# A change to a kernel

A Trainium2 kernel in raw Bass. Each change is traced through the code before it is run; then its result is given, and at the end why.

## The inputs

The reference program's inputs, by name, type and shape:

~~~text
x: float32 [12500, 64]
src: int32 [400000]
dst: int32 [400000]
edge_attr_64: float32 [400000, 64]
L0_gnn_W_lin: float32 [64, 64]
L0_gnn_b_lin: float32 [64]
L0_gnn_W1_agg: float32 [64, 16]
L0_gnn_W1_root: float32 [64, 16]
L0_gnn_b1: float32 [16]
L0_gnn_W2_agg: float32 [16, 64]
L0_gnn_W2_root: float32 [16, 64]
L0_gnn_b2: float32 [64]
L1_gnn_Wn: float32 [64, 64]
L1_gnn_bn: float32 [64]
L1_gnn_We1: float32 [64, 64]
L1_gnn_be1: float32 [64]
L1_gnn_We2: float32 [64, 64]
L1_gnn_be2: float32 [64]
L1_gnn_Wc: float32 [64, 64]
L1_gnn_bc: float32 [64]
L1_gnn_Wp: float32 [64, 64]
L1_gnn_bp: float32 [64]
~~~

## The kernel

This version passes the check below. Parts that the changes do not touch are left out, as marked.

~~~python
import concourse.bass as bass
import concourse.mybir as mybir
from contextlib import ExitStack
F32 = mybir.dt.float32
F32R = mybir.dt.float32r
I32 = mybir.dt.int32
BF16 = mybir.dt.bfloat16
F16 = mybir.dt.float16
ALU = mybir.AluOpType
ACT = mybir.ActivationFunctionType
AX = mybir.AxisListType
P = 128
V = 12500
E = 400000
F = 64
H = 16
LOG2 = 0.6931471805599453
EPS = 1e-5
SLOTS = 25
EB = P * SLOTS
NB = E // EB
# ... lines 22 to 25 left out
WIN = 128
NW = -(-V // WIN)
VP = NW * WIN
# ... lines 29 to 43 stand in the diff
SIZE = (3, 2, 3, 2)
SEL = sum(SIZE)
NGR = len(SIZE)
AT = (0, 3, 5, 8)
BANK0 = (0, 3, 0, 3)
HI2 = 4
HI1 = 25
SPAN = HI2 * P
PICK = HI1 * H
# ... lines 53 to 59 stand in the diff
        def sb(name, shape, dt=F32):
            return ctx.enter_context(nc.sbuf_tensor(name, shape, dt))
        def pb(name, shape):
            return ctx.enter_context(nc.psum_tensor(name, shape, F32))
        def sem(name):
            return ctx.enter_context(nc.semaphore(name))
        p1_table = nc.dram_tensor("p1_table", (VN, ROW0), BF16).ap()
        h1_table = nc.dram_tensor("h1_table", (VN, ROW0), BF16).ap()
# ... lines 68 to 74 stand in the diff
        ident = sb("ident", [P, P])
        iota_i = sb("iota_i", [P, P], I32)
        iota_row = sb("iota_row", [P, WIN])
        win_base_i = sb("win_base_i", [P, NW + 1], I32)
# ... lines 79 to 81 left out
        ones_row = sb("ones_row", [1, P])
        ones_blk = sb("ones_blk", [F, P])
        ones_all = sb("ones_all", [NB, P])
        base_diag = sb("base_diag", [NB, NB])
        w_linT = sb("w_linT", [F, F])
# ... lines 87 to 93 stand in the diff
        w2_diag = sb("w2_diag", [CQ * (H + 1), CQ * F])
        wn_2 = sb("wn_2", [P, P])
        bn_all = sb("bn_all", [P, F])
        bp_all = sb("bp_all", [P, F])
        wc = sb("wc", [F, F])
        wp_2 = sb("wp_2", [P, F])
# ... lines 100 to 104 left out
        c_bc = sb("c_bc", [P, 1])
        n_bc = sb("n_bc", [P, 1])
        bc_off = sb("bc_off", [P, 1])
# ... lines 108 to 111 left out
        dst_f = sb("dst_f", [P, NB, SLOTS])
# ... lines 113 to 122 left out
        rows = [big[:, u, :].rearrange("p (j f) -> p j f", f=F) for u in range(2)]
        msgs = [big[:, u // 2, :].bitcast(BF16)[:, u % 2 * SLOTS * ROW0:(u % 2 + 1) * SLOTS * ROW0]
                .rearrange("p (j f) -> p j f", f=ROW0) for u in range(4)]
        hot0 = [hot[h][:, :, :].rearrange("p j w -> p (j w)").bitcast(BF16)[:, 0:(b - a) * WIN]
                .rearrange("p (j w) -> p j w", w=WIN) for h, (a, b) in enumerate(HALVES)]
# ... lines 128 to 134 left out
        acc = sb("acc", [F, ACC])
        x1 = sb("x1", [P, NQ, F])
        root = sb("root", [P, NQ, H])
        h1_deg = sb("h1_deg", [P, NQ, H + 1])
        h1_degT = sb("h1_degT", [CQ * (H + 1), NPACK * P])
        deg = sb("deg", [P, NQ])
        inv_deg = sb("inv_deg", [P, NQ])
        mid = ExitStack()
        split_sb = mid.enter_context(nc.sbuf_tensor("split_sb", [P, HI1 * HI2, 2 * H], F32R))
        banks = pb("banks", [P, 8 * 512])
# ... lines 145 to 150 stand in the diff
        small = sem("small")
        sel_src_in = sem("sel_src_in")
        sel_digits = sem("sel_digits")
# ... lines 154 to 160 left out
        a_x_in = [sem(f"a_x_in{k}") for k in range(4)]
        a_w_psum = sem("a_w_psum")
        a_w = sem("a_w")
        a_psum = sem("a_psum")
        a_tab = sem("a_tab")
        a_root = sem("a_root")
        a_p1 = sem("a_p1")
        a_store = sem("a_store")
        x_in = sem("x_in")
        loads = [(w_linT[:, :], W_linT), (w1_both[:, 0:H], W1_agg), (w1_both[:, H:2 * H], W1_root), (c_lin[:, :], b_lin),
                 (r_b1[:, :], b1), (we2[:, :], We2T), (r_be2[:, :], be2),
                 (c_be1[0:F, :], be1), (c_be1[F:P, :], be1), (c_bc[0:F, :], bc), (c_bc[F:P, :], bc),
                 (w2_parts[:, :], W2_parts), (w2_diag[:, :], W2_diag), (wc[:, :], WcT),
                 (wp_2[0:F, :], WpT), (wp_2[F:P, :], WpT),
                 (bn_all[:, :], bn.to_broadcast([P, F])), (bp_all[:, :], bp.to_broadcast([P, F]))]
# ... lines 176 to 201 stand in the diff
        sel_p_i = big[:, 1, 0:SB].bitcast(I32)
        sel_digit = [hot[d][:, :, :].rearrange("p j w -> p (j w)")[:, 0:SB].rearrange("p (j n) -> p j n", n=NB)
                     for d in range(2)]
        assert SB <= SLOTS * F
        tiles = ExitStack()
        dst_ext = tiles.enter_context(nc.sbuf_tensor("dst_ext", [P, 2, NB], F32))
# ... lines 208 to 235 stand in the diff
                pool.memset(upto[:, :], 1.0)
                pool.memset(ones_row[:, :], 1.0)
                pool.memset(ones_blk[:, :], 1.0)
                pool.memset(ones_all[:, :], 1.0)
# ... lines 240 to 245 stand in the diff
                pool.wait_ge(iotas, 1)
                pool.affine_select(out=ident[:, :], in_=ident[:, :], compare_op=ALU.not_equal, fill=1.0,
                                   base=0, pattern=[[-1, P]], channel_multiplier=1)
                pool.affine_select(out=upto[:, :], in_=upto[:, :], compare_op=ALU.is_ge, fill=0.0,
                                   base=0, pattern=[[1, P]], channel_multiplier=-1)
                pool.memset(add_parts[:, :], 0.0)
                pool.memset(tab[:, :, ONES:LO], 1.0)
                pool.drain().then_inc(iotas, 1)
                pool.wait_ge(iotas, 2)
                pool.memset(others_f, -BIG)
                pool.drain()
# ... lines 257 to 265 left out
                pool.drain()
                pool.affine_select(out=others_f, in_=others_f, compare_op=ALU.not_equal,
# ... lines 268 to 286 stand in the diff
                    last = act.copy(sel_row[:, k * P:k * P + w], bank[k // 4][0:NB, 0:w])
# ... lines 288 to 310 stand in the diff
                for k in range(2 * SEL):
                    last = pe.transpose(bank[k // 4][0:NB, (k % 4) * P:(k % 4 + 1) * P],
                                        sel_digit[k // SEL][:, k % SEL, :], ident[:, :])
                last.then_inc(sel_turned, 1)
                pe.wait_ge(small, 1)
                for k in range(2):
                    last = pe.transpose(bank[5][0:NB, k * P:(k + 1) * P], dst_ext[:, k, :], ident[:, :])
                last.then_inc(ext_psum, 1)
# ... lines 319 to 328 left out
            def _(dve):
                dve.wait_ge(iotas, 1)
                dve.tensor_copy(iota_row[:, :], iota_i[:, :])
# ... lines 332 to 386 stand in the diff
                dve.drain()
                dve.tensor_copy(win_lo[:, :], ext_t[:, 0:1])
                dve.tensor_tensor(win_hi[:, :], ext_t[:, 1:2], ext_t[:, 0:1], ALU.subtract)
# ... lines 390 to 397 left out
                dve.tensor_scalar(win_n[:, :], win_n[:, :], 1.0, None, ALU.add).then_inc(ext_sb, 1)
# ... lines 399 to 416 left out
        def pick_phase(tag, table, buf, hots, tiles):
# ... lines 418 to 423 left out
            hi_hot = [tiles.enter_context(nc.sbuf_tensor(f"{tag}_hi_hot{gr}", [P, SIZE[gr] * P], F32R)) for gr in range(NGR)]
# ... lines 425 to 444 left out
            with nc.Block() as block:
# ... lines 446 to 486 left out
                def _(act):
                    def low_hots(gr, n, turn, u):
# ... lines 489 to 499 left out
                        act.activation(low_hot[gr][:, :, :], off, ACT.Relu, bias=1.0,
                                       scale=-1.0).then_inc(low_made, 1)
# ... lines 502 to 633 left out
        def gate_phase(tag, table, buf, hots, tiles):
# ... lines 635 to 668 left out
            with nc.Block() as block:
# ... lines 670 to 776 left out
                def _(dve):
# ... lines 778 to 787 left out
                    def second_values(n):
                        for q in range(NG):
                            cs, w = cols_of(q)
                            dve.wait_ge(z2_psum, NG * n + q + 1)
                            dve.tensor_tensor(gate_e[:, cs], pZ[q][:, 0:w], be2_wide[:, 0:w],
                                              ALU.add).then_inc(u_made, 1)
# ... lines 794 to 799 left out
                    def make_hot(h, n, window, used):
# ... lines 801 to 803 left out
                        dve.scalar_tensor_tensor(
# ... lines 805 to 807 left out
                            ALU.subtract, ALU.is_equal).then_inc(hot_made[h], 1)
                    def add_up(n, g, u, values_ahead=True):
                        since, to, first = windows(dve, n, True)
                        dve.wait_ge(gathered[u], 16 * SLOTS * (g + 1))
                        dve.sem_inc(waited, 1)
                        dve.drain()
                        h = big[:, u, :]
                        dve.scalar_tensor_tensor(h, gate_e[:, 0:SLOTS * F], -LOG2, h, ALU.add,
                                                 ALU.mult).then_inc(gated, 1)
# ... lines 817 to 821 left out
                        with dve.Fori(since, to) as visit:
# ... lines 823 to 832 left out
                            a_w = acc[0:F, bass.ds(start, WIN)]
                            dve.tensor_tensor(a_w, a_w, sums[0:F, 0:WIN], ALU.add).then_inc(acc_added, 1)
# ... lines 835 to 853 left out
        b_psum = sem("b_psum")
        b_pre = sem("b_pre")
        b_h = sem("b_h")
        b_tab = sem("b_tab")
# ... lines 858 to 861 left out
        tiles = ExitStack()
        tab, top, low = table_tiles(tiles, "b", BCUT[1])
        mean = tiles.enter_context(nc.sbuf_tensor("mean", [P, BCUT[1], H], F32))
# ... lines 865 to 870 stand in the diff
                for c in range(NBC):
                    for q in range(BCUT[c], BCUT[c + 1]):
                        at = (q - BCUT[c]) * (H + 1)
                        last = pe.matmul(bank[c][:, at:at + H + 1], window(q), add_parts[:, :], start=True, stop=True)
                    last.then_inc(b_psum, 1)
                pe.wait_ge(b_hd, NBC)
                for k in range(NPACK):
                    last = pe.transpose(bank[4 + k // 4][0:CQ * (H + 1), k % 4 * P:(k % 4 + 1) * P],
                                        h1_deg[:, k * CQ:(k + 1) * CQ, :].rearrange("p q c -> p (q c)"), ident[:, :])
                last.then_inc(b_hdT_psum, 1)
            @block.vector
            def _(dve):
                def pre(c):
                    a, b = BCUT[c], BCUT[c + 1]
                    ps = bank[c][:, 0:(b - a) * (H + 1)].rearrange("p (q c) -> p q c", c=H + 1)
                    dve.wait_ge(b_psum, c + 1)
# ... lines 887 to 890 left out
                    dve.tensor_tensor(mean[:, 0:b - a, :], ps[:, :, 0:H],
                                      inv_deg[:, a:b].unsqueeze(2).to_broadcast([P, b - a, H]), ALU.mult)
                    dve.drain()
                    dve.tensor_tensor(root[:, a:b, :], mean[:, 0:b - a, :], root[:, a:b, :], ALU.add).then_inc(b_pre, 1)
                for c in range(NBC + 1):
                    if c < NBC:
# ... lines 897 to 909 stand in the diff
                    act.copy(h1_degT[:, k * P:k * P + w], bank[4 + k // 4][0:CQ * (H + 1), 0:w])
            @block.gpsimd
            def _(pool):
                pool.memset(tab[:, :, ONES:LO], 1.0).then_inc(b_ones, 1)
                for c in range(NBC):
                    a, b = BCUT[c], BCUT[c + 1]
                    pool.wait_ge(b_h, c + 1)
# ... lines 917 to 924 stand in the diff
                for c in range(NBC):
                    a, b = BCUT[c], BCUT[c + 1]
                    sp.wait_ge(b_tab, c + 1)
                    sp.dma_start(h1_v[:, a:b, :], tab[:, a:b, :]).then_inc(b_store, 16)
                sp.wait_ge(b_store, 16 * NBC)
# ... lines 930 to 933 left out
        c_psum = sem("c_psum")
# ... lines 935 to 949 left out
        var = sb("var", [P, NQ])
        rstd = sb("rstd", [P, NQ])
        sq = [sb(f"sq{b}", [P, CQ, F]) for b in range(2)]
        tiles = ExitStack()
        tanh_t = [tiles.enter_context(nc.sbuf_tensor(f"tanh{b}", [P, CQ, F], F32)) for b in range(3)]
        x1T = [tiles.enter_context(nc.sbuf_tensor(f"x1T{b}", [P, GQ * F], F32)) for b in range(2)]
        hn_o = [tiles.enter_context(nc.sbuf_tensor(f"hn_o{b}", [P, GQ, F], F32)) for b in range(2)]
        def pack(t, k):
            return t[:, k * CQ:(k + 1) * CQ, :]
# ... lines 959 to 964 left out
        def center(dve, k, made):
# ... lines 966 to 970 left out
            dve.tensor_tensor(y, y, per_node(st_mean, 0, CQ), ALU.subtract).then_inc(made, 1)
        with nc.Block() as block:
            @block.tensor
            def _(pe):
                for k in range(NPACK):
# ... lines 976 to 979 left out
                    for i in range(CQ):
                        last = pe.matmul(o[:, i * F:(i + 1) * F], window(k * CQ + i), w2_parts[:, :], start=False,
                                         stop=(i == CQ - 1))
                    last.then_inc(c_psum, 1)
                def turn(g):
# ... lines 985 to 988 left out
                    for i in range(0, b - a, 2):
                        last = pe.transpose(bank[3 + g % 2][:, i * F:(i + 2) * F],
                                            x1[:, a + i:a + i + 2, :].rearrange("p q f -> p (q f)"), ident[:, :])
                    last.then_inc(f_xT_psum, 1)
                def products(g):
# ... lines 994 to 997 left out
                    for i in range(0, b - a, 2):
                        last = pe.matmul(bank[5 + g % 2][:, i * F:(i + 2) * F], x1T[g % 2][:, i * F:(i + 2) * F],
                                         wn_2[:, :], start=True, stop=True)
                    last.then_inc(f_hn_psum, 1)
# ... lines 1002 to 1007 left out
            def _(dve):
                dve.wait_ge(x_in, 16)
                def scale(k):
                    dve.wait_ge(c_psum, k + 1)
                    if k >= 3:
                        dve.wait_ge(c_y, k - 2)
                    dve.tensor_tensor(tanh_t[k % 3][:, :, :], by_node(bank[k % 3], CQ),
                                      per_node(inv_deg, k * CQ, (k + 1) * CQ), ALU.mult).then_inc(c_scaled, 1)
                def variance(k):
                    dve.wait_ge(c_sq, k + 1)
                    dve.tensor_reduce(var[:, k * CQ:(k + 1) * CQ], sq[k % 2][:, :, :], AX.X, ALU.add).then_inc(c_var, 1)
# ... lines 1019 to 1028 left out
                dve.tensor_scalar(var[:, :], var[:, :], 1.0 / F, EPS, ALU.mult, ALU.add).then_inc(c_var, 1)
                dve.wait_ge(f_rstd, 1)
                def evac(g):
# ... lines 1032 to 1035 left out
                    dve.tensor_tensor(hn_o[g % 2][:, 0:b - a, :], by_node(bank[5 + g % 2], b - a),
                                      bn_all[:, :].unsqueeze(1).to_broadcast([P, b - a, F]), ALU.add).then_inc(f_out, 1)
                for g in range(NGQ + 2):
                    if g < NGQ:
                        a, b = group(g)
                        dve.tensor_tensor(x1[:, a:b, :], x1[:, a:b, :], per_node(rstd, a, b), ALU.mult).then_inc(f_x1, 1)
# ... lines 1042 to 1044 left out
            def _(act):
                for k in range(NPACK + 3):
                    if k < NPACK:
# ... lines 1048 to 1053 stand in the diff
                            act.wait_ge(c_var, k - 4)
                        act.activation(sq[(k - 3) % 2][:, :, :], pack(x1, k - 3), ACT.Square).then_inc(c_sq, 1)
                act.wait_ge(c_var, NPACK + 1)
                act.activation(rstd[:, :], var[:, :], ACT.Ln)
                act.drain()
                act.activation(rstd[:, :], rstd[:, :], ACT.Exp, scale=-0.5).then_inc(f_rstd, 1)
                for g in range(NGQ):
# ... lines 1061 to 1064 left out
                    act.copy(x1T[g % 2][:, 0:(b - a) * F], bank[3 + g % 2][:, 0:(b - a) * F]).then_inc(f_xT, 1)
            @block.gpsimd
            def _(pool):
                pool.wait_ge(x_in, 16)
# ... lines 1069 to 1077 stand in the diff
                    pool.wait_ge(f_xT_psum, g + 1)
                    pool.tensor_tensor(x1[:, a:b, :], x1[:, a:b, :],
                                       bp_all[:, :].unsqueeze(1).to_broadcast([P, b - a, F]), ALU.add)
# ... lines 1081 to 1094 left out
        d_s = sem("d_s")
        d_o_psum = sem("d_o_psum")
        d_y = sem("d_y")
        d_mid = sem("d_mid")
        d_sq = sem("d_sq")
        d_var = sem("d_var")
# ... lines 1101 to 1168 stand in the diff
                    dve.drain()
                    center(dve, k, d_mid)
                def variance(k):
                    v = var[:, k * CQ:(k + 1) * CQ]
                    dve.wait_ge(d_sq, k + 1)
# ... lines 1174 to 1184 stand in the diff
                    pool.wait_ge(d_rstd, k + 1)
                    if k >= 2:
                        pool.wait_ge(d_store[k % 2], 16 * (k // 2))
                    pool.tensor_tensor(out_o[k % 2][:, :, :], pack(x1, k), per_node(rstd, k * CQ, (k + 1) * CQ),
                                       ALU.mult).then_inc(d_out, 1)
            @block.sync
            def _(sp):
                for k in range(NPACK):
                    sp.wait_ge(d_out, k + 1)
# ... lines 1194 to 1200 stand in the diff
           L1_gnn_be2, L1_gnn_Wc, L1_gnn_bc, L1_gnn_Wp, L1_gnn_bp):
    import numpy as np
    import concourse.bacc as bacc
    from concourse.bass_utils import run_bass_kernel_spmd
    def col(a):
        return np.asarray(a).reshape(-1, 1)
    def row(a):
        return np.asarray(a).reshape(1, -1)
    def turned(a):
# ... lines 1210 to 1216 stand in the diff
    w2a, w2r = np.asarray(L0_gnn_W2_agg), np.asarray(L0_gnn_W2_root)
    w2_parts = np.concatenate([w2a, w2a, np.zeros_like(w2a), w2a])
    w2_diag = np.zeros((CQ * (H + 1), CQ * F), np.float32)
# ... lines 1220 to 1226 stand in the diff
    nc = bacc.Bacc("TRN2", target_bir_lowering=False, num_devices=1)
    arrays, args = {}, []
    for name, value in zip(_INS, values):
        a = np.ascontiguousarray(value)
# ... lines 1231 to 1236 left out
~~~

## The check

Each version is built for the chip and then run in the instruction-level simulator with its race detector on. The run must end, and the outputs must be finite and agree with the reference within bounds. A version can fail by a data race, a semaphore race, a deadlock, NaN or inf, wrong values, a read of memory that it has not written, or a refusal by the build. The simulator fills memory that was never written with NaN and refuses most reads of bytes that still belong to an earlier tile.

## Change 1, to the kernel above

~~~diff
--- before.py
+++ after.py
@@ -29,15 +29,18 @@
 ACC = V - 1 + WIN
 NQ = NW
 VN = P * NQ
-XCUT = (0, 25, 50, 74, NQ)
-ACUT = (0, 64, NQ)
+NPAIR = NQ // 2
+XCUT = (0, 8, 24, 40, NPAIR)
+ACUT = (0, 24, NPAIR)
 BCUT = (0, 30, 60, 90, NQ)
 CQ = 7
 NPACK = NQ // CQ
 GQ = 8
 NGQ = -(-NQ // GQ)
 HALF = VN // 2
-DCUT = tuple(range(0, HALF, 512)) + (HALF,)
+DQ = 7
+ND = NQ // DQ
+DN = DQ * F
 assert NB * EB == E and VN <= ACC and NPACK * CQ == NQ
 ROW0 = 4 * H
 HI, MID, ONES, LO = 0, H, 2 * H, 3 * H
@@ -53,7 +56,7 @@
 TOP12 = -4096
 BIG = 2.0 ** 126
 assert HI1 * HI2 >= NW and PICK <= 512
-def gnn_kernel(nc, x, xw, src, dst, edge_t, W_linT, b_lin, W1_agg, W1_root, b1, W2_parts, W2_diag, WnT, bn, We1T, be1,
+def gnn_kernel(nc, x, xw, src, src_sel, dst_all, edge_t, W_linT, b_lin, W1_agg, W1_root, b1, W2_parts, W2_diag, WnT, bn, We1T, be1,
                We2T, be2, WcT, bc, WpT, bp, out):
     ctx = ExitStack()
     with ctx:
@@ -68,7 +71,6 @@
         hn_table = nc.dram_tensor("hn_table", (VN, F), F32).ap()
         sel_dram = nc.dram_tensor("sel_dram", (NB, 2 * SEL * P), F16).ap()
         src_v = src.rearrange("(n p j) -> n p j", p=P, j=SLOTS)
-        dst_v = dst.rearrange("(n p j) -> p n j", p=P, j=SLOTS)
         def nodes(t):
             return t.rearrange("(p q) c -> p q c", q=NQ)
         x_v, out_v, p1_v, h1_v, hn_v = nodes(x), nodes(out), nodes(p1_table), nodes(h1_table), nodes(hn_table)
@@ -87,7 +89,8 @@
         w1_both = sb("w1_both", [F, 2 * H])
         c_lin = sb("c_lin", [F, 1])
         r_b1 = sb("r_b1", [1, H])
-        w1_all = sb("w1_all", [F, 2 * H])
+        w1_pair = sb("w1_pair", [P, 4 * H])
+        zero_col = sb("zero_col", [F, 1])
         bias_1 = sb("bias_1", [1, 2 * H])
         bias_wide = sb("bias_wide", [1, 16, 2 * H])
         w2_parts = sb("w2_parts", [ROW0, F])
@@ -145,6 +148,7 @@
         bank = [banks[:, i * 512:(i + 1) * 512] for i in range(8)]
         waited = sem("waited")
         weights_in = sem("weights_in")
+        first_in = sem("first_in")
         dst_in = sem("dst_in")
         iotas = sem("iotas")
         consts = sem("consts")
@@ -176,26 +180,27 @@
         corners = [(we1_2[0:F, 0:F], We1T), (we1_2[F:P, F:P], We1T),
                    (we2_2[0:F, 0:F], We2T), (we2_2[F:P, F:P], We2T),
                    (wn_2[0:F, 0:F], WnT), (wn_2[F:P, F:P], WnT)]
-        ALL_IN = 16 * (len(loads) + len(corners))
+        FIRST = 5
+        ALL_IN = 16 * (len(loads) - FIRST + len(corners))
         def table_tiles(tiles, tag, most):
             tab = tiles.enter_context(nc.sbuf_tensor(f"{tag}_tab", [P, NQ, ROW0], BF16))
             top = tiles.enter_context(nc.sbuf_tensor(f"{tag}_top", [P, most, H], I32))
             low = tiles.enter_context(nc.sbuf_tensor(f"{tag}_low", [P, most, H], F32))
             return tab, top, low
-        def table_rows(dve, v, a, b, made):
-            top_i, low_n = top[:, 0:b - a, :], low[:, 0:b - a, :]
+        def table_rows(dve, v, rows, split, top_i, low_n, made):
+            def part(at):
+                return rows[..., at:at + H]
             dve.drain()
-            dve.tensor_copy(tab[:, a:b, HI:HI + H], v)
+            dve.tensor_copy(part(HI), v)
             dve.tensor_single_scalar(top_i, v.bitcast(I32), TOP12, ALU.bitwise_and)
             dve.drain()
-            dve.tensor_tensor(low_n, v, tab[:, a:b, HI:HI + H], ALU.subtract)
-            dve.tensor_copy(split_sb[:, a:b, 0:H], top_i.bitcast(F32))
+            dve.tensor_tensor(low_n, v, part(HI), ALU.subtract)
+            dve.tensor_copy(split[..., 0:H], top_i.bitcast(F32))
             dve.drain()
-            dve.tensor_copy(tab[:, a:b, MID:MID + H], low_n)
-            dve.tensor_tensor(split_sb[:, a:b, H:2 * H], v, top_i.bitcast(F32), ALU.subtract)
+            dve.tensor_copy(part(MID), low_n)
+            dve.tensor_tensor(split[..., H:2 * H], v, top_i.bitcast(F32), ALU.subtract)
             dve.drain()
-            dve.tensor_tensor(tab[:, a:b, LO:LO + H], low_n, tab[:, a:b, MID:MID + H],
-                              ALU.subtract).then_inc(made, 1)
+            dve.tensor_tensor(part(LO), low_n, part(MID), ALU.subtract).then_inc(made, 1)
         SB = SEL * NB
         sel_src_i = big[:, 0, 0:SB].bitcast(I32)
         sel_src = sel_src_i.rearrange("p (n j) -> p n j", j=SEL)
@@ -208,28 +213,39 @@
         sel_row = tiles.enter_context(nc.sbuf_tensor("sel_row", [NB, 2 * SEL * P], F16))
         sel_q = tiles.enter_context(nc.sbuf_tensor("sel_q", [P, SEL, NB], F32))
         sel_a_i = tiles.enter_context(nc.sbuf_tensor("sel_a_i", [P, SEL, NB], I32))
-        tab, top, low = table_tiles(tiles, "a", ACUT[1])
+        tab, top, low = table_tiles(tiles, "a", 2 * (NPAIR - ACUT[1]))
         p1_n = tiles.enter_context(nc.sbuf_tensor("p1_n", [P, NQ, H], F32))
-        x_w = acc[:, 0:VN]
-        a_out = banks[:, 0:NQ * 2 * H].rearrange("p (q c) -> p q c", c=2 * H)
+        x_w = x1[:, :, :].rearrange("p q f -> p (q f)")
+        a_out = banks[:, 0:NQ * 2 * H].rearrange("p (i w c) -> p w i c", w=2, c=2 * H)
+        def halves(t):
+            return t.rearrange("p (w i) c -> p w i c", w=2)
         with nc.Block() as block:
             @block.sync
             def _(sp):
                 for k in range(4):
                     sp.dma_start(x_w[:, XCUT[k] * P:XCUT[k + 1] * P], xw[:, XCUT[k] * P:XCUT[k + 1] * P]
                                  ).then_inc(a_x_in[k], 16)
-                    if k == 0:
-                        sp.dma_start(dst_f[:, :, :].bitcast(I32), dst_v).then_inc(dst_in, 16)
-                sp.dma_start(sel_src, src.rearrange("(n p j) -> p n j", p=P, j=SLOTS)
-                             [:, :, SLOTS - SEL:]).then_inc(sel_src_in, 16)
+                    if k == 1:
+                        sp.dma_start(sel_src_i, src_sel).then_inc(sel_src_in, 16)
+                    if k == 2:
+                        sp.dma_start(dst_f[:, :, :].rearrange("p n j -> p (n j)").bitcast(I32), dst_all
+                                     ).then_inc(dst_in, 16)
+                for tile, dram in loads[FIRST:]:
+                    sp.dma_start(tile, dram).then_inc(weights_in, 16)
+                sp.wait_ge(iotas, 1)
+                for tile, dram in corners:
+                    sp.dma_start(tile, dram).then_inc(weights_in, 16)
                 for c in range(2):
                     sp.wait_ge(a_tab, c + 1)
-                    sp.dma_start(p1_v[:, ACUT[c]:ACUT[c + 1], :], tab[:, ACUT[c]:ACUT[c + 1], :]).then_inc(a_store, 16)
+                    for w in range(2):
+                        a, b = w * NPAIR + ACUT[c], w * NPAIR + ACUT[c + 1]
+                        sp.dma_start(p1_v[:, a:b, :], tab[:, a:b, :]).then_inc(a_store, 16)
+                sp.wait_ge(a_psum, 7)
                 sp.dma_start(x1[:, :, :], x_v).then_inc(x_in, 16)
                 sp.wait_ge(sel_rows, 1)
                 sp.dma_start(sel_dram, sel_row[:, :]).then_inc(sel_out, 16)
                 sp.wait_ge(sel_out, 16)
-                sp.wait_ge(a_store, 32)
+                sp.wait_ge(a_store, 64)
             @block.gpsimd
             def _(pool):
                 pool.memset(ident[:, :], 0.0)
@@ -240,6 +256,8 @@
                 pool.memset(we1_2[:, :], 0.0)
                 pool.memset(we2_2[:, :], 0.0)
                 pool.memset(wn_2[:, :], 0.0)
+                pool.memset(w1_pair[:, :], 0.0)
+                pool.memset(zero_col[:, :], 0.0)
                 pool.iota(node_off_i[:, :], pattern=[[-P, HI2]], base=0, channel_multiplier=-1)
                 pool.iota(iota_i[:, :], pattern=[[1, WIN]], base=0, channel_multiplier=0)
                 pool.iota(win_base_i[:, :], pattern=[[WIN, NW + 1]], base=0, channel_multiplier=0).then_inc(iotas, 1)
@@ -268,19 +286,17 @@
                                    fill=0.0, base=0, pattern=[[-1, HI1], [0, H]],
                                    channel_multiplier=1).then_inc(consts, 1)
                 pool.drain()
-                pool.wait_ge(a_psum, 7)
-                pool.memset(acc[:, :], 0.0)
             @block.scalar
             def _(act):
-                for tile, dram in loads:
-                    act.dma_start(tile, dram).then_inc(weights_in, 16)
+                for tile, dram in loads[0:FIRST]:
+                    act.dma_start(tile, dram).then_inc(first_in, 16)
                 act.wait_ge(iotas, 1)
-                for tile, dram in corners:
-                    act.dma_start(tile, dram).then_inc(weights_in, 16)
+                act.copy(acc[:, :], zero_col[:, :].to_broadcast([F, ACC]))
                 for c in range(2):
-                    act.wait_ge(a_psum, (4, 7)[c])
-                    act.copy(p1_n[:, ACUT[c]:ACUT[c + 1], :], a_out[:, ACUT[c]:ACUT[c + 1], 0:H]).then_inc(a_p1, 1)
-                    act.copy(root[:, ACUT[c]:ACUT[c + 1], :], a_out[:, ACUT[c]:ACUT[c + 1], H:2 * H]).then_inc(a_root, 1)
+                    a, b = ACUT[c], ACUT[c + 1]
+                    act.wait_ge(a_psum, (3, 7)[c])
+                    act.copy(halves(p1_n[:, :, :])[:, :, a:b, :], a_out[:, :, a:b, 0:H]).then_inc(a_p1, 1)
+                    act.copy(halves(root[:, :, :])[:, :, a:b, :], a_out[:, :, a:b, H:2 * H]).then_inc(a_root, 1)
                 act.wait_ge(sel_turned, 1)
                 for k in range(0, 2 * SEL, 4):
                     w = min(4, 2 * SEL - k) * P
@@ -288,23 +304,24 @@
                 last.then_inc(sel_rows, 1)
             @block.tensor
             def _(pe):
-                pe.wait_ge(consts, 1)
-                pe.wait_ge(weights_in, ALL_IN)
-                pe.matmul(bank[7][0:F, 0:2 * H], w_linT[:, :], w1_both[:, :], start=True, stop=True)
+                pe.wait_ge(first_in, 16 * FIRST)
+                for w in range(2):
+                    pe.matmul(bank[7][w * F:(w + 1) * F, 0:2 * H], w_linT[:, :], w1_both[:, :], start=True, stop=True)
                 pe.matmul(bank[7][0:1, 2 * H:4 * H], c_lin[:, :], w1_both[:, :], start=True,
                           stop=True).then_inc(a_w_psum, 1)
                 pe.wait_ge(a_w, 1)
                 for b in range(7):
-                    n = min(16, NQ - 16 * b)
-                    for k in range(4):
-                        if XCUT[k] < 16 * b + n and (b == 0 or XCUT[k] >= 16 * b - 1):
-                            pe.wait_ge(a_x_in[k], 16)
-                    pe.matmul(bank[b][:, 0:n * 2 * H], ones_row[:, :], bias_wide[:, 0:n, :], start=True, stop=False)
+                    n = min(8, NPAIR - 8 * b)
+                    if 8 * b in XCUT:
+                        pe.wait_ge(a_x_in[XCUT.index(8 * b)], 16)
+                    pe.matmul(bank[b][:, 0:n * 4 * H], ones_row[:, :], bias_wide[:, 0:2 * n, :], start=True, stop=False)
                     for i in range(n):
-                        q = 16 * b + i
-                        last = pe.matmul(bank[b][:, i * 2 * H:(i + 1) * 2 * H], x_w[:, q * P:(q + 1) * P],
-                                         w1_all[:, :], start=False, stop=(i == n - 1))
+                        k = 8 * b + i
+                        last = pe.matmul(bank[b][:, i * 4 * H:(i + 1) * 4 * H], x_w[:, k * P:(k + 1) * P],
+                                         w1_pair[:, :], start=False, stop=(i == n - 1))
                     last.then_inc(a_psum, 1)
+                pe.wait_ge(consts, 1)
+                pe.wait_ge(weights_in, ALL_IN)
                 pe.wait_ge(a_tab, 2)
                 pe.wait_ge(a_root, 2)
                 pe.wait_ge(sel_digits, 1)
@@ -332,55 +349,63 @@
                 dve.tensor_copy(win_base[:, :], win_base_i[:, :])
                 dve.tensor_copy(node_off[:, :], node_off_i[:, :])
                 dve.tensor_scalar(hi_key[:, :], node_off_i[:, 0:1], -1.0, None, ALU.mult)
-                dve.wait_ge(dst_in, 16)
-                dve.tensor_copy(dst_f[:, :, :], dst_f[:, :, :].bitcast(I32))
-                dve.drain()
-                dve.tensor_reduce(dst_ext[:, 0, :], dst_f[:, :, :], AX.X, ALU.min)
-                dve.tensor_reduce(dst_ext[:, 1, :], dst_f[:, :, :], AX.X, ALU.max).then_inc(small, 1)
-                dve.wait_ge(weights_in, ALL_IN)
+                dve.wait_ge(iotas, 2)
+                dve.wait_ge(a_w_psum, 1)
+                for w in range(2):
+                    dve.tensor_copy(w1_pair[w * F:(w + 1) * F, w * 2 * H:(w + 1) * 2 * H],
+                                    bank[7][w * F:(w + 1) * F, 0:2 * H])
+                dve.tensor_copy(bias_1[:, 0:H], bank[7][0:1, 2 * H:3 * H])
+                dve.tensor_tensor(bias_1[:, H:2 * H], bank[7][0:1, 3 * H:4 * H], r_b1[:, :], ALU.add)
+                dve.drain()
+                dve.tensor_copy(bias_wide[:, :, :], bias_1[:, :].unsqueeze(1).to_broadcast([1, 16, 2 * H])).then_inc(a_w, 1)
                 dve.wait_ge(consts, 1)
                 dve.tensor_copy(others[:, :, :], others_f)
                 dve.tensor_scalar(split_sb[:, NQ:, :].rearrange("p a c -> p (a c)"), others_f[:, 0:4, :]
                                   .rearrange("p a f -> p (a f)"), 0.0, None, ALU.mult)
-                dve.wait_ge(a_w_psum, 1)
-                dve.tensor_copy(w1_all[:, :], bank[7][0:F, 0:2 * H])
-                dve.tensor_copy(bias_1[:, 0:H], bank[7][0:1, 2 * H:3 * H])
-                dve.tensor_tensor(bias_1[:, H:2 * H], bank[7][0:1, 3 * H:4 * H], r_b1[:, :], ALU.add)
-                dve.drain()
-                dve.tensor_copy(bias_wide[:, :, :], bias_1[:, :].unsqueeze(1).to_broadcast([1, 16, 2 * H])).then_inc(a_w, 1)
+                dve.wait_ge(sel_src_in, 16)
+                src_n = sel_src_i.rearrange("p (j n) -> p j n", n=NB)
+                dve.tensor_single_scalar(sel_p_i, sel_src_i, 1, ALU.arith_shift_right)
+                dve.drain()
+                dve.tensor_single_scalar(sel_p_i, sel_p_i, 2675, ALU.mult)
+                dve.drain()
+                dve.tensor_single_scalar(sel_p_i, sel_p_i, 17, ALU.arith_shift_right)
+                dve.tensor_copy(sel_q[:, :, :], src_n)
+                dve.drain()
+                dve.tensor_copy(sel_digit[0], sel_p_i.rearrange("p (j n) -> p j n", n=NB))
+                dve.drain()
+                dve.scalar_tensor_tensor(sel_q[:, :, :], sel_digit[0], -float(NQ), sel_q[:, :, :], ALU.mult, ALU.add)
+                dve.drain()
+                dve.tensor_copy(sel_a_i[:, :, :], sel_q[:, :, :])
+                dve.drain()
+                dve.tensor_single_scalar(sel_a_i[:, :, :], sel_a_i[:, :, :], HI2.bit_length() - 1, ALU.arith_shift_right)
+                dve.drain()
+                dve.tensor_copy(sel_digit[1], sel_a_i[:, :, :])
+                dve.drain()
+                dve.scalar_tensor_tensor(sel_q[:, :, :], sel_digit[1], -float(HI2), sel_q[:, :, :], ALU.mult, ALU.add)
+                dve.drain()
+                dve.scalar_tensor_tensor(sel_digit[0], sel_q[:, :, :], float(P), sel_digit[0], ALU.mult, ALU.add)
+                dve.drain()
+                dve.sem_inc(sel_digits, 1)
+                for c in range(2):
+                    if c == 1:
+                        dve.wait_ge(dst_in, 16)
+                        dve.tensor_copy(dst_f[:, :, :], dst_f[:, :, :].bitcast(I32))
+                        dve.drain()
+                        dve.tensor_reduce(dst_ext[:, 0, :], dst_f[:, :, :], AX.X, ALU.min)
+                        dve.tensor_reduce(dst_ext[:, 1, :], dst_f[:, :, :], AX.X, ALU.max).then_inc(small, 1)
+                    a, b = ACUT[c], ACUT[c + 1]
+                    dve.wait_ge(a_p1, c + 1)
+                    table_rows(dve, halves(p1_n[:, :, :])[:, :, a:b, :], halves(tab[:, :, :])[:, :, a:b, :],
+                               halves(split_sb[:, 0:NQ, :])[:, :, a:b, :],
+                               top[:, 0:2 * (b - a), :].rearrange("p (w i) h -> p w i h", w=2),
+                               low[:, 0:2 * (b - a), :].rearrange("p (w i) h -> p w i h", w=2), a_tab)
+                dve.wait_ge(weights_in, ALL_IN)
                 dve.tensor_scalar(n_be1[:, :], c_be1[:, :], -1.0, None, ALU.mult)
                 dve.tensor_scalar(n_bc[:, :], c_bc[:, :], -1.0, None, ALU.mult)
                 dve.tensor_scalar(bc_off[:, :], c_bc[:, :], -LOG2, None, ALU.add)
                 dve.tensor_scalar(be1_off[:, :], c_be1[0:F, :], -LOG2, None, ALU.add)
                 dve.drain()
                 dve.tensor_scalar(be1_wide[:, :], ones_blk[:, :], be1_off[:, :], None, ALU.mult)
-                for c in range(2):
-                    dve.wait_ge(a_p1, c + 1)
-                    table_rows(dve, p1_n[:, ACUT[c]:ACUT[c + 1], :], ACUT[c], ACUT[c + 1], a_tab)
-                dve.wait_ge(sel_src_in, 16)
-                src_n = sel_src_i.rearrange("p (n j) -> p j n", j=SEL)
-                dve.tensor_single_scalar(sel_p_i, sel_src_i, 1, ALU.arith_shift_right)
-                dve.drain()
-                dve.tensor_single_scalar(sel_p_i, sel_p_i, 2675, ALU.mult)
-                dve.drain()
-                dve.tensor_single_scalar(sel_p_i, sel_p_i, 17, ALU.arith_shift_right)
-                dve.tensor_copy(sel_q[:, :, :], src_n)
-                dve.drain()
-                dve.tensor_copy(sel_digit[0], sel_p_i.rearrange("p (n j) -> p j n", j=SEL))
-                dve.drain()
-                dve.scalar_tensor_tensor(sel_q[:, :, :], sel_digit[0], -float(NQ), sel_q[:, :, :], ALU.mult, ALU.add)
-                dve.drain()
-                dve.tensor_copy(sel_a_i[:, :, :], sel_q[:, :, :])
-                dve.drain()
-                dve.tensor_single_scalar(sel_a_i[:, :, :], sel_a_i[:, :, :], HI2.bit_length() - 1, ALU.arith_shift_right)
-                dve.drain()
-                dve.tensor_copy(sel_digit[1], sel_a_i[:, :, :])
-                dve.drain()
-                dve.scalar_tensor_tensor(sel_q[:, :, :], sel_digit[1], -float(HI2), sel_q[:, :, :], ALU.mult, ALU.add)
-                dve.drain()
-                dve.scalar_tensor_tensor(sel_digit[0], sel_q[:, :, :], float(P), sel_digit[0], ALU.mult, ALU.add)
-                dve.drain()
-                dve.sem_inc(sel_digits, 1)
                 dve.wait_ge(ext_psum, 1)
                 dve.tensor_reduce(ext_t[:, 0:1], bank[5][0:NB, 0:P], AX.X, ALU.min)
                 dve.tensor_reduce(ext_t[:, 1:2], bank[5][0:NB, P:2 * P], AX.X, ALU.max)
@@ -865,6 +890,9 @@
         NBC = len(BCUT) - 1
         def window(q):
             return acc[0:ROW0, q:VN:NQ]
+        def clear(act, a, b):
+            act.copy(acc[:, 0:VN].rearrange("f (p q) -> f p q", q=NQ)[:, :, a:b],
+                     zero_col[:, :].unsqueeze(2).to_broadcast([F, P, b - a]))
         with nc.Block() as block:
             @block.tensor
             def _(pe):
@@ -897,13 +925,16 @@
                         pre(c)
                     if c > 0:
                         dve.wait_ge(b_h, c)
-                        table_rows(dve, root[:, BCUT[c - 1]:BCUT[c], :], BCUT[c - 1], BCUT[c], b_tab)
+                        a, b = BCUT[c - 1], BCUT[c]
+                        table_rows(dve, root[:, a:b, :], tab[:, a:b, :], split_sb[:, a:b, :], top[:, 0:b - a, :],
+                                   low[:, 0:b - a, :], b_tab)
             @block.scalar
             def _(act):
                 for c in range(NBC):
                     act.wait_ge(b_pre, c + 1)
                     h = root[:, BCUT[c]:BCUT[c + 1], :]
                     act.activation(h, h, ACT.Tanh).then_inc(b_h, 1)
+                    clear(act, BCUT[c], BCUT[c + 1])
                 act.wait_ge(b_hdT_psum, 1)
                 for k in range(0, NPACK, 4):
                     w = min(4, NPACK - k) * P
@@ -917,8 +948,6 @@
                     pool.tensor_copy(h1_deg[:, a:b, H:H + 1], deg[:, a:b].unsqueeze(2))
                     pool.tensor_tensor(h1_deg[:, a:b, 0:H], root[:, a:b, :],
                                        deg[:, a:b].unsqueeze(2).to_broadcast([P, b - a, H]), ALU.mult).then_inc(b_hd, 1)
-                pool.wait_ge(b_psum, NBC)
-                pool.memset(acc[:, :], 0.0)
             @block.sync
             def _(sp):
                 sp.wait_ge(b_ones, 1)
@@ -1048,6 +1077,7 @@
                         act.wait_ge(c_scaled, k + 1)
                         t = tanh_t[k % 3][:, :, :]
                         act.activation(t, t, ACT.Tanh).then_inc(c_tanh, 1)
+                        clear(act, k * CQ, (k + 1) * CQ)
                     if k >= 3:
                         act.wait_ge(c_mid, k - 2)
                         if k >= 5:
@@ -1069,9 +1099,6 @@
                 for k in range(NPACK):
                     pool.wait_ge(c_tanh, k + 1)
                     pool.tensor_tensor(pack(x1, k), tanh_t[k % 3][:, :, :], pack(x1, k), ALU.add).then_inc(c_y, 1)
-                pool.wait_ge(c_psum, NPACK)
-                pool.drain()
-                pool.memset(acc[:, :], 0.0)
                 pool.drain()
                 for g in range(NGQ):
                     a, b = group(g)
@@ -1101,68 +1128,77 @@
         d_rstd = sem("d_rstd")
         d_out = sem("d_out")
         d_store = [sem(f"d_store{b}") for b in range(2)]
-        ND = len(DCUT) - 1
-        soft = sb("soft", [P, HALF])
-        logs = [sb(f"logs{b}", [P, 512]) for b in range(2)]
+        soft = [sb(f"soft{b}", [P, DN]) for b in range(3)]
+        logs = [sb(f"logs{b}", [P, DN]) for b in range(2)]
+        by_p = acc[:, 0:VN].rearrange("f (p q) -> f p q", q=NQ)
         out_o = [sb(f"out_o{b}", [P, CQ, F]) for b in range(2)]
         with nc.Block() as block:
             @block.tensor
             def _(pe):
-                for c in range(ND):
-                    a, b = DCUT[c], DCUT[c + 1]
+                def gate(c):
                     if c >= 2:
                         pe.wait_ge(d_s, c - 1)
                     for h in range(2):
-                        last = pe.matmul(bank[c % 2][h * F:(h + 1) * F, 0:b - a], wc[:, :],
-                                         acc[0:F, h * HALF + a:h * HALF + b], start=True, stop=True)
+                        last = pe.matmul(bank[c % 2][h * F:(h + 1) * F, 0:DN], wc[:, :],
+                                         by_p[:, h * F:(h + 1) * F, c * DQ:(c + 1) * DQ], start=True, stop=True)
                     last.then_inc(d_psum, 1)
-                pe.wait_ge(d_s, ND)
-                for k in range(NPACK):
+                def project(k):
                     o = bank[2 + k % 3]
+                    pe.wait_ge(d_s, k + 1)
                     if k >= 3:
                         pe.wait_ge(d_y, k - 2)
-                    for i in range(CQ):
+                    for i in range(DQ):
                         for h in range(2):
                             last = pe.matmul(o[h * F:(h + 1) * F, i * F:(i + 1) * F],
-                                             soft[h * F:(h + 1) * F, k * CQ + i:HALF:NQ], wp_2[h * F:(h + 1) * F, :],
+                                             soft[k % 3][h * F:(h + 1) * F, i:DN:DQ], wp_2[h * F:(h + 1) * F, :],
                                              start=True, stop=True)
                     last.then_inc(d_o_psum, 1)
+                gate(0)
+                for c in range(ND):
+                    if c + 1 < ND:
+                        gate(c + 1)
+                    project(c)
             @block.scalar
             def _(act):
                 act.preload_act_table_set("natural_log_exp_and_others")
-                for c in range(ND):
-                    n = DCUT[c + 1] - DCUT[c]
-                    lg = logs[c % 2][:, 0:n]
+                def logs_of(c):
+                    lg = logs[c % 2][:, :]
                     act.wait_ge(d_psum, c + 1)
                     if c >= 2:
                         act.wait_ge(d_s, c - 1)
-                    act.activation(lg, bank[c % 2][:, 0:n], ACT.Abs, bias=c_bc[:, :])
+                    act.activation(lg, bank[c % 2][:, 0:DN], ACT.Abs, bias=c_bc[:, :])
                     act.drain()
                     act.activation(lg, lg, ACT.Exp, scale=-1.0)
                     act.drain()
                     act.activation(lg, lg, ACT.Ln, bias=1.0).then_inc(d_log, 1)
-                for k in range(NPACK + 1):
-                    if k < NPACK:
-                        act.wait_ge(d_mid, k + 1)
-                        if k >= 2:
-                            act.wait_ge(d_var, k - 1)
-                        act.activation(sq[k % 2][:, :, :], pack(x1, k), ACT.Square).then_inc(d_sq, 1)
-                    if k > 0:
-                        r = rstd[:, (k - 1) * CQ:k * CQ]
-                        act.wait_ge(d_var, k)
-                        act.activation(r, var[:, (k - 1) * CQ:k * CQ], ACT.Ln)
-                        act.drain()
-                        act.activation(r, r, ACT.Exp, scale=-0.5).then_inc(d_rstd, 1)
+                def square(k):
+                    act.wait_ge(d_mid, k + 1)
+                    if k >= 2:
+                        act.wait_ge(d_var, k - 1)
+                    act.activation(sq[k % 2][:, :, :], pack(x1, k), ACT.Square).then_inc(d_sq, 1)
+                def root_of(k):
+                    r = rstd[:, k * CQ:(k + 1) * CQ]
+                    act.wait_ge(d_var, k + 1)
+                    act.activation(r, var[:, k * CQ:(k + 1) * CQ], ACT.Ln)
+                    act.drain()
+                    act.activation(r, r, ACT.Exp, scale=-0.5).then_inc(d_rstd, 1)
+                for c in range(ND + 3):
+                    if c < ND:
+                        logs_of(c)
+                    if 2 <= c < ND + 2:
+                        square(c - 2)
+                    if c >= 3:
+                        root_of(c - 3)
             @block.vector
             def _(dve):
-                for c in range(ND):
-                    a, b = DCUT[c], DCUT[c + 1]
-                    s = soft[:, a:b]
+                def softplus(c):
+                    v = soft[c % 3][:, :]
                     dve.wait_ge(d_log, c + 1)
-                    dve.scalar_tensor_tensor(s, bank[c % 2][:, 0:b - a], n_bc[:, :], logs[c % 2][:, 0:b - a],
-                                             ALU.max, ALU.add)
+                    if c >= 3:
+                        dve.wait_ge(d_o_psum, c - 2)
+                    dve.scalar_tensor_tensor(v, bank[c % 2][:, 0:DN], n_bc[:, :], logs[c % 2][:, :], ALU.max, ALU.add)
                     dve.drain()
-                    dve.tensor_scalar(s, s, bc_off[:, :], None, ALU.add).then_inc(d_s, 1)
+                    dve.tensor_scalar(v, v, bc_off[:, :], None, ALU.add).then_inc(d_s, 1)
                 def residual(k):
                     dve.wait_ge(d_o_psum, k + 1)
                     dve.tensor_tensor(pack(x1, k), by_node(bank[2 + k % 3], CQ), pack(x1, k), ALU.add).then_inc(d_y, 1)
@@ -1174,11 +1210,13 @@
                     dve.tensor_reduce(v, sq[k % 2][:, :, :], AX.X, ALU.add)
                     dve.drain()
                     dve.tensor_scalar(v, v, 1.0 / F, EPS, ALU.mult, ALU.add).then_inc(d_var, 1)
-                for k in range(NPACK + 1):
-                    if k < NPACK:
-                        residual(k)
-                    if k > 0:
-                        variance(k - 1)
+                for c in range(ND + 3):
+                    if c < ND:
+                        softplus(c)
+                    if 1 <= c < ND + 1:
+                        residual(c - 1)
+                    if 3 <= c:
+                        variance(c - 3)
             @block.gpsimd
             def _(pool):
                 for k in range(NPACK):
@@ -1194,7 +1232,7 @@
                     sp.dma_start(pack(out_v, k), out_o[k % 2][:, :, :]).then_inc(d_store[k % 2], 16)
                 sp.wait_ge(d_store[0], 16 * (NPACK - NPACK // 2))
                 sp.wait_ge(d_store[1], 16 * (NPACK // 2))
-_INS = ["x", "xw", "src", "dst", "edge_t", "W_linT", "b_lin", "W1_agg", "W1_root", "b1", "W2_parts", "W2_diag",
+_INS = ["x", "xw", "src", "src_sel", "dst_all", "edge_t", "W_linT", "b_lin", "W1_agg", "W1_root", "b1", "W2_parts", "W2_diag",
         "WnT", "bn", "We1T", "be1", "We2T", "be2", "WcT", "bc", "WpT", "bp"]
 def kernel(x, src, dst, edge_attr_64, L0_gnn_W_lin, L0_gnn_b_lin, L0_gnn_W1_agg, L0_gnn_W1_root, L0_gnn_b1,
            L0_gnn_W2_agg, L0_gnn_W2_root, L0_gnn_b2, L1_gnn_Wn, L1_gnn_bn, L1_gnn_We1, L1_gnn_be1, L1_gnn_We2,
@@ -1210,7 +1248,9 @@
         return np.asarray(a).T
     x_all = np.zeros((VN, F), np.float32)
     x_all[0:V] = np.asarray(x)
-    x_windows = x_all.reshape(P, NQ, F).transpose(2, 1, 0).reshape(F, VN)
+    x_windows = x_all.reshape(P, 2, NPAIR, F).transpose(1, 3, 2, 0).reshape(P, NPAIR * P)
+    src_rows = np.asarray(src).reshape(NB, P, SLOTS)[:, :, SLOTS - SEL:].transpose(1, 2, 0).reshape(P, SEL * NB)
+    dst_rows = np.asarray(dst).reshape(NB, P, SLOTS).transpose(1, 0, 2).reshape(P, NB * SLOTS)
     e_rows = np.zeros((NB, P, 2 * PAIRS, F), np.float32)
     e_rows[:, :, 0:SLOTS, :] = np.asarray(edge_attr_64).reshape(NB, P, SLOTS, F)
     e_turned = e_rows.reshape(NB, P, PAIRS, 2, F).transpose(0, 3, 4, 2, 1).reshape(NB, P, PAIRS * P)
@@ -1220,7 +1260,7 @@
     for i in range(CQ):
         w2_diag[i * (H + 1):i * (H + 1) + H, i * F:(i + 1) * F] = w2r
         w2_diag[i * (H + 1) + H, i * F:(i + 1) * F] = np.asarray(L0_gnn_b2)
-    values = [x_all, x_windows, src, dst, e_turned, turned(L0_gnn_W_lin), col(L0_gnn_b_lin), L0_gnn_W1_agg,
+    values = [x_all, x_windows, src, src_rows, dst_rows, e_turned, turned(L0_gnn_W_lin), col(L0_gnn_b_lin), L0_gnn_W1_agg,
               L0_gnn_W1_root, row(L0_gnn_b1), w2_parts, w2_diag, turned(L1_gnn_Wn), row(L1_gnn_bn),
               turned(L1_gnn_We1), col(L1_gnn_be1), turned(L1_gnn_We2), row(L1_gnn_be2), turned(L1_gnn_Wc),
               col(L1_gnn_bc), turned(L1_gnn_Wp), row(L1_gnn_bp)]
~~~

### Trace

1. Hunks in order.
 - Constants: NPAIR=49, XCUT=(0,8,24,40,49), ACUT=(0,24,49), DQ=7, ND=14, DN=448; DCUT goes.
 - Signature, `_INS`, host: `dst` replaced by `src_sel` [128,1250] and `dst_all` [128,3125]; `xw` becomes [128,6272].
 - Buffers: `w1_all` becomes `w1_pair` [128,64]; new `zero_col` [64,1], semaphore `first_in`.
 - `ALL_IN` reduced by the first five loads; `table_rows` takes its views as arguments.
 - Phase A: `x_w` moves from `acc` to `x1`; `a_out` pairs windows; DMA queues, PE waits and DVE order change; `acc` zeroed by ACT.
 - Phases B and C: Pool memsets of `acc` replaced by ACT `clear`.
 - Phase D: `soft` becomes three [128,448] buffers; the engines' loops are interleaved.

2. Shapes. NW=98, VN=12544. `x1` has 98*64=6272 columns, equal to 49*128. Host `reshape(P, 2, NPAIR, F).transpose(1, 3, 2, 0)` puts node p*98+w*49+k at row w*64+f, column k*128+p. With `w1_pair` block diagonal, matmul k gives 64 columns, 32 for w=0 and 32 for w=1. Bank b takes 8 pairs, 512 columns; bank 6 takes pair 48 alone. `a_out` "p (i w c) -> p w i c" and `halves` (q=w*49+i) agree.

3. `w1_pair` and bias. Who writes the off-diagonal zeros? Pool's memset, ahead of the iota that posts `iotas`; DVE waits `iotas` 2, then `a_w_psum` 1, then copies the two blocks. PE's two products target partitions 0-63 and 64-127 of bank 7; the third, with start, clears bits only, and nothing accumulates there. `r_b1` and `c_lin` are among the first five loads, and PE waits 80 on `first_in` before `a_w_psum`, so DVE is covered through PE. `dve.drain()` precedes the `bias_wide` copy carrying `a_w`. `ones_row` is also older than `iotas`, so PE's later `consts` wait leaves it covered.

4. x arrival. `8 * b in XCUT` is true for b=0,1,3,5, waiting a_x_in[0..3]. Bank 2 (pairs 16-23) lies in piece 1, bank 4 (32-39) in piece 2, bank 6 in piece 3. The bias matmul starts each bank; all later ones add, bits being set over n*64 columns. ACT waits `a_psum` 3 for pairs 0-23, exactly banks 0-2, while PE writes 3-6.

5. Does reloading `x1` overtake the reads? `sp.wait_ge(a_psum, 7)` precedes it, and matmuls complete in program order per the Trainium skill's page "TensorE: Matmul & The Clock Gate". Phase C still waits `x_in`.

6. Weights: 13 remaining loads plus 6 corners give 304 = ALL_IN, all on `weights_in` from SP. Corners follow `iotas` 1, after their memsets. PE and DVE both still wait ALL_IN; DVE does so before `n_be1`.

7. Order on DVE: `a_w`, consts, selection digits, table 0, dst, table 1, weights, `ext_psum`. SP issues src, dst and weights before its first `a_tab` wait; PE's waits `a_tab` 2, `a_root` 2, `sel_digits` and `small` are all met before DVE reaches `ext_psum`. No cycle. Banks 0-5 are reused only after `a_root` 2, which follows ACT's last `a_out` read.

8. Selection layout: src_rows is (p, j, n), and `src_n`, `sel_p_i` and `sel_digit` all use "p (j n)". 6249*2675=16,716,075 stays below 2^24. dst_rows (p, n, j) matches `dst_f`. Could `others_f` be overwritten by early writers? Its definition is left out. The earlier version already filled `acc`, `x1` and `big[:, 0]` by DMA without waiting for it, and DVE copies it before writing `sel_p_i` or the digits.

9. `table_rows` in A: free shape 2 x 24 x 16, then 2 x 25 x 16; `top` and `low` have 50 rows, enough for 48 and 50. Three free dimensions fit the 3-D patterns of tensor_tensor. Drains stand between dependent steps. The ones column of `tab` is covered by `iotas` 2. Four stores make 64. The scratch shrinks from 64 to 50 rows, and `soft` from 25,088 to 5,376 bytes, so space falls.

10. `acc` zeroing. In A, ACT waits `iotas` 1, then writes all 12627 columns from `zero_col`. Pool cores each run in order, so the iota's completion covers the memset before it. In B, `clear` for chunk c follows `b_pre` c+1, itself behind `b_psum` c+1: PE has finished those windows. Chunks 0-30, 30-60, 60-90, 90-98 cover all q. ACT's writes interleave with PE reads of other q, but at different addresses (p*98+q). Columns 12544-12626 are never cleared again; is that harmful? They are zeroed once in A, and both `window` and `by_p` stop at VN, so nothing reads their sums.

11. In C, `clear` of 7k..7k+6 follows `c_scaled` k+1, which follows `c_psum` k+1. Fourteen packs cover 98. The removed Pool wait on `c_psum` guarded only that memset; the x1 updates keep `f_xT_psum`.

12. Phase D mapping. `by_p[:, h*64:(h+1)*64, 7c:7c+7]` gives 448 columns p*7+i; `soft[...][..., i:DN:DQ]` picks 64 nodes of window 7k+i, landing on partitions h*64+p, as `pack(x1, k)` needs. N=448 fits one bank.

13. Phase D buffers. gate(2) waits `d_s` 1: softplus(0) has read bank 0, and ACT read it earlier still. logs(2) waits the same for logs[0]. softplus(3) waits `d_o_psum` 1, so project(0) has left soft[0]. project(3) waits `d_y` 1 before bank 2. For c=13 the values are `d_s` 12, `d_o_psum` 11 and `d_y` 11, all consistent.

14. Phase D deadlock? Trip c=5: ACT logs(5) needs gate(5), which needs softplus(3); square(3) needs `d_mid` 4 from residual(3) in DVE trip 4; root_of(2) needs variance(2) in DVE trip 5, whose predecessors softplus(5) and residual(4) need logs(5) (already issued) and project(4), behind gate(5). variance(2) needs square(2) from ACT trip 4. Every dependency points back. Tail: square(13) at c=15, variance(13) and root_of(13) at c=16; residual(13) at c=14. All close.

15. Weighing: the riskiest new access is ACT's strided clearing of `acc` beside PE's window reads; `act.wait_ge(b_pre, c + 1)` and `act.wait_ge(c_scaled, k + 1)` close it. The `rows[..., at:at + H]` indexing is a small remaining build risk. The forecast is a pass.

Verdict before the run: it passes the check (chance of passing: 82 in 100).

### Result

The version passed the check.

## Why change 1 passed

A near version failed with a data race:

~~~text
RaceCondition: Single-core race (core 0)
WRITE(hot0) without proper synchronization with prior op WRITE(hot0) which is Pool instruction #30, but this WRITE is only synchronized with Pool instructions through #23.
Prior Instruction I-115 :  PL TensorScalarAffineSelect out=[dt.float32@hot0_set:[[1664, 128], [1, 400]]] in=[R[Pool_zero], dt.float32@hot0_set:[[1664, 128], [1, 400]]] base=0 pattern=[[-1, 25], [0, 16]] channel_multiplier=1 compare_op=AluOpType.not_equal fill_value=nan  update:S[consts]++1
Current Instruction I-281 : DVE TensorCopy out=[dt.float32@hot0_set:[[1664, 128], [1, 1250]]] in=[dt.int32@big_set+1600:[[3200, 128], [1, 1250]]] 
~~~

From that version to this one (the hunks that bear on the fault; 3 others are left out):

~~~diff
--- before.py
+++ after.py
@@ -358,38 +359,39 @@
                 dve.drain()
                 dve.tensor_copy(bias_wide[:, :, :], bias_1[:, :].unsqueeze(1).to_broadcast([1, 16, 2 * H])).then_inc(a_w, 1)
-                dve.wait_ge(sel_src_in, 16)
-                src_n = sel_src_i.rearrange("p (j n) -> p j n", n=NB)
-                dve.tensor_single_scalar(sel_p_i, sel_src_i, 1, ALU.arith_shift_right)
-                dve.drain()
-                dve.tensor_single_scalar(sel_p_i, sel_p_i, 2675, ALU.mult)
-                dve.drain()
-                dve.tensor_single_scalar(sel_p_i, sel_p_i, 17, ALU.arith_shift_right)
-                dve.tensor_copy(sel_q[:, :, :], src_n)
-                dve.drain()
-                dve.tensor_copy(sel_digit[0], sel_p_i.rearrange("p (j n) -> p j n", n=NB))
-                dve.drain()
-                dve.scalar_tensor_tensor(sel_q[:, :, :], sel_digit[0], -float(NQ), sel_q[:, :, :], ALU.mult, ALU.add)
-                dve.drain()
-                dve.tensor_copy(sel_a_i[:, :, :], sel_q[:, :, :])
-                dve.drain()
-                dve.tensor_single_scalar(sel_a_i[:, :, :], sel_a_i[:, :, :], HI2.bit_length() - 1, ALU.arith_shift_right)
-                dve.drain()
-                dve.tensor_copy(sel_digit[1], sel_a_i[:, :, :])
-                dve.drain()
-                dve.scalar_tensor_tensor(sel_q[:, :, :], sel_digit[1], -float(HI2), sel_q[:, :, :], ALU.mult, ALU.add)
-                dve.drain()
-                dve.scalar_tensor_tensor(sel_digit[0], sel_q[:, :, :], float(P), sel_digit[0], ALU.mult, ALU.add)
-                dve.drain()
-                dve.sem_inc(sel_digits, 1)
-                dve.wait_ge(dst_in, 16)
-                dve.tensor_copy(dst_f[:, :, :], dst_f[:, :, :].bitcast(I32))
-                dve.drain()
-                dve.tensor_reduce(dst_ext[:, 0, :], dst_f[:, :, :], AX.X, ALU.min)
-                dve.tensor_reduce(dst_ext[:, 1, :], dst_f[:, :, :], AX.X, ALU.max).then_inc(small, 1)
                 dve.wait_ge(consts, 1)
                 dve.tensor_copy(others[:, :, :], others_f)
                 dve.tensor_scalar(split_sb[:, NQ:, :].rearrange("p a c -> p (a c)"), others_f[:, 0:4, :]
                                   .rearrange("p a f -> p (a f)"), 0.0, None, ALU.mult)
+                dve.wait_ge(sel_src_in, 16)
+                src_n = sel_src_i.rearrange("p (j n) -> p j n", n=NB)
+                dve.tensor_single_scalar(sel_p_i, sel_src_i, 1, ALU.arith_shift_right)
+                dve.drain()
+                dve.tensor_single_scalar(sel_p_i, sel_p_i, 2675, ALU.mult)
+                dve.drain()
+                dve.tensor_single_scalar(sel_p_i, sel_p_i, 17, ALU.arith_shift_right)
+                dve.tensor_copy(sel_q[:, :, :], src_n)
+                dve.drain()
+                dve.tensor_copy(sel_digit[0], sel_p_i.rearrange("p (j n) -> p j n", n=NB))
+                dve.drain()
+                dve.scalar_tensor_tensor(sel_q[:, :, :], sel_digit[0], -float(NQ), sel_q[:, :, :], ALU.mult, ALU.add)
+                dve.drain()
+                dve.tensor_copy(sel_a_i[:, :, :], sel_q[:, :, :])
+                dve.drain()
+                dve.tensor_single_scalar(sel_a_i[:, :, :], sel_a_i[:, :, :], HI2.bit_length() - 1, ALU.arith_shift_right)
+                dve.drain()
+                dve.tensor_copy(sel_digit[1], sel_a_i[:, :, :])
+                dve.drain()
+                dve.scalar_tensor_tensor(sel_q[:, :, :], sel_digit[1], -float(HI2), sel_q[:, :, :], ALU.mult, ALU.add)
+                dve.drain()
+                dve.scalar_tensor_tensor(sel_digit[0], sel_q[:, :, :], float(P), sel_digit[0], ALU.mult, ALU.add)
+                dve.drain()
+                dve.sem_inc(sel_digits, 1)
                 for c in range(2):
+                    if c == 1:
+                        dve.wait_ge(dst_in, 16)
+                        dve.tensor_copy(dst_f[:, :, :], dst_f[:, :, :].bitcast(I32))
+                        dve.drain()
+                        dve.tensor_reduce(dst_ext[:, 0, :], dst_f[:, :, :], AX.X, ALU.min)
+                        dve.tensor_reduce(dst_ext[:, 1, :], dst_f[:, :, :], AX.X, ALU.max).then_inc(small, 1)
                     a, b = ACUT[c], ACUT[c + 1]
                     dve.wait_ge(a_p1, c + 1)
~~~

The easiest place to break was the selection arithmetic, which this change moves ahead of the table work. `sel_digit[0]` is a view of `hot[0]`. `others_f` has no printed definition, but the message shows a Pool `affine_select` (I-115, pattern `[[-1, 25], [0, 16]]`, 400 elements) writing `hot0` and then incrementing `consts`. That pattern matches the printed `[[-1, HI1], [0, H]]`.

In the near version DVE ran the digits before `dve.wait_ge(consts, 1)`. I-281 fits `dve.tensor_copy(sel_digit[0], sel_p_i...)`: 1250 = SB elements, source at `big_set+1600`, destination `hot0`. DVE was synchronized only through Pool instruction #23, while the prior write is #30, so the two writes were unordered.

Here `dve.wait_ge(consts, 1)` and `dve.tensor_copy(others[:, :, :], others_f)` come before `sel_src_in` and every digit write. The wait orders Pool's write. DVE's queue, with the drains before the first digit write, keeps the copy of `others_f` ahead of the overwrite.

The kernel before the change had the same protection, since its digits came after that wait. The deciding rule comes from the message: a write must be synchronized with another engine's earlier write of the same bytes. The other differing lines do not bear on this pair.

On a chip. No chip run of this version is shown, and a pass in the simulator leaves that open.

The trace in hindsight. The forecast was right. Step 8 decided it: "DVE copies it before writing sel_p_i or the digits". Together with the consts wait listed in step 7, that order is what the near version lacked. `others_f` is left out, so step 8 could not name the shared buffer.

Step 8 also says the earlier version filled "`acc`, `x1` and `big[:, 0]` by DMA without waiting for it". For `x1` that is false: its load stood after both `sp.wait_ge(a_tab, c + 1)` waits, and DVE copied `others_f` before `table_rows`.

Step 10's "nothing reads their sums" is too broad: the `a_w` add reads WIN columns of `acc`, and ACC = 12627 leaves room for starts up to 12499. The start itself is left out.

The result settles the clearing and phase D doubts for the simulator only.

To carry over. When work is moved earlier on one engine, find every other use of the scratch bytes it writes, and check that the wait for the engine that filled them, and the last read of them, still come first.
